# A change to a kernel

A Trainium2 kernel in Tile. Each change is traced through the code before it is run; then its result is given, and at the end why.

## The kernel

This version passes the check below.

~~~python
from contextlib import ExitStack, nullcontext
import numpy as np
import concourse.bass as bass
import concourse.tile as tile
from concourse import mybir
from concourse._compat import with_exitstack
F32 = mybir.dt.float32
F16 = mybir.dt.float16
F8 = mybir.dt.float8e4
I32 = mybir.dt.int32
I8 = mybir.dt.int8
U8 = mybir.dt.uint8
U16 = mybir.dt.uint16
AF = mybir.ActivationFunctionType
ALU = mybir.AluOpType
SIZE = {F32: 4, I32: 4, F16: 2}
PSUM = bass.MemoryType.PSUM
DRAM = bass.MemoryType.DRAM
B, H, L, N = 32, 64, 1024, 64
INTER = 2752
GH, GI = 8, 22
NT = 43
NI = 21
PIECE, ZBYTES = 2048, 66560
DN_CUTS = [(0, 8), (8, 16), (16, 22)]
KSCALE = 64.0
PLACES = {("a", "pair"): 1, ("a", "single"): 2, ("b", "pair"): 3}
MAGIC = 12582912.0
RATES = {"first": (0.5, 4.6), "fill": (1.0, 0.8), "third": 0.5, "convs": 1.9}
HOP, MM, LANDING = 220.0, 215.7, 6000.0
LAG, HEAD_STARTS = 2, [4, 2, 1]
DVE_ROOM, ACT_ROOM = 1200.0, 1500.0
LOG2E = 1.4426950408889634
LN2_HI = 0.693359375
LN2_LO = -2.12194440e-4
TWO_PI = 6.283185307179586
EXPM1 = (0.00139338, 0.00836325, 0.04166646, 0.16666577, 0.5, 1.0)
def split_bits(v, *bits):
    parts = []
    for b in bits:
        e = np.floor(np.log2(abs(v)))
        q = 2.0 ** (e - b + 1)
        p = np.floor(v / q) * q
        parts.append(float(p))
        v -= p
    return parts + [float(np.float32(v))]
C1, C2, C3 = split_bits(TWO_PI, 8, 8)
NCONST = 109
def shape_constants():
    c = np.zeros((128, NCONST), np.float32)
    c[:, 0:32] = np.arange(32)
    c[:, 32:64] = 32 * np.arange(32)
    c[:64, 64], c[64:, 64] = 0.0, -0.25
    c[:64, 65], c[64:, 65] = -0.25, 0.0
    c[:64, 66], c[64:, 66] = 2.0, -2.0
    c[:, 67] = np.array([0, 4] * 64, np.int32).view(np.float32)
    c[:, 76] = 1.0
    c[:, 108] = -64.0
    c[:, 68:76] = np.arange(128)[:, None] + 128 * np.arange(8)[None, :]
    return c
def head_coefficients(nc, side, co, temp, prm, sgn, h0, nh):
    t = lambda n=1: temp([128, n, nh], F32) if n > 1 else temp([128, nh], F32)
    ts, tt, stt = nc.vector.tensor_scalar, nc.vector.tensor_tensor, nc.vector.scalar_tensor_tensor
    gt, gs = side.tensor_tensor, side.tensor_scalar
    hs = slice(h0, h0 + nh)
    wide = lambda a: a.unsqueeze(1).to_broadcast([128, 2, nh])
    def expm1_parts(x):
        n = x.shape[1] if len(x.shape) == 3 else 1
        k, r, q, p2 = t(n), t(n), t(n), t(n)
        ts(k, x, LOG2E, MAGIC, ALU.mult, ALU.add)
        ts(k, k, -MAGIC, None, ALU.add)
        stt(r, k, -LN2_HI, x, ALU.mult, ALU.add)
        stt(r, k, -LN2_LO, r, ALU.mult, ALU.add)
        yield
        ts(p2.bitcast(I32), k, 127.0, 8388608.0, ALU.add, ALU.mult)
        ts(q, r, EXPM1[0], None, ALU.mult)
        for c in EXPM1[1:]:
            stt(q, q, c, r, ALU.add, ALU.mult)
        yield
        return q, p2
    ex = t(2)
    ts(ex, prm[:, 0:2, hs], -87.0, 88.0, ALU.max, ALU.min)
    q, p2 = yield from expm1_parts(ex)
    stt(ex, q, 1.0, p2, ALU.add, ALU.mult)
    ea, dt = ex[:, 0], ex[:, 1]
    aim, c2 = prm[:, 2, hs], prm[:, 3:5, hs]
    na, wh, wl = (co[k][:, hs] for k in ("na", "wh", "wl"))
    w, m = t(), t()
    stt(na, ea, -1.0, dt, ALU.mult, ALU.mult)
    tt(w, aim, dt, ALU.mult)
    yield True
    ts(wh, w, 1.0 / TWO_PI, MAGIC / 8192.0, ALU.mult, ALU.add)
    ts(wh, wh, -MAGIC / 8192.0, None, ALU.add)
    stt(wl, wh, -C1, w, ALU.mult, ALU.add)
    yield
    stt(wl, wh, -C2, wl, ALU.mult, ALU.add)
    stt(wl, wh, -C3, wl, ALU.mult, ALU.add)
    ts(m, wh, MAGIC, -MAGIC, ALU.add, ALU.add)
    tt(wh, wh, m, ALU.subtract)
    ts(wl, wl, 1.0 / TWO_PI, None, ALU.mult)
    yield
    fr, sn, sh = t(), t(), t()
    tt(fr, wh, wl, ALU.add)
    ts(fr, fr, 0.5, -0.5, ALU.min, ALU.max)
    a2, m2, d, p, q2, wri, sd, wa, wb = t(), t(), t(), t(2), t(2), t(2), t(2), t(2), t(2)
    gt(a2, ea, ea, ALU.mult)
    gt(m2, aim, aim, ALU.mult)
    gt(d, a2, m2, ALU.add)
    yield
    gt(p, c2, wide(ea), ALU.mult)
    gt(q2, c2, wide(aim), ALU.mult)
    gt(wri[:, 0], q2[:, 1], p[:, 0], ALU.subtract)
    gt(wri[:, 1], q2[:, 0], p[:, 1], ALU.add)
    yield True
    nc.scalar.activation(sh, fr, AF.Sin, scale=3.1415925)
    nc.scalar.activation(sn, fr, AF.Sin, scale=6.283185)
    nc.vector.reciprocal(d, d)
    gs(sd[:, 0], d, sgn, None, ALU.mult)
    gs(sd[:, 1], d, 2.0, None, ALU.mult)
    yield
    gt(wa, wri, sd, ALU.mult)
    gt(wb[:, 0], wri[:, 1], sd[:, 0], ALU.mult)
    gt(wb[:, 1], wri[:, 0], sd[:, 1], ALU.mult)
    x2 = t()
    ts(x2, na, -87.0, None, ALU.max)
    q, p2 = yield from expm1_parts(x2)
    yield
    em, e = t(), t()
    tt(em, q, p2, ALU.mult)
    stt(e, q, 1.0, p2, ALU.add, ALU.mult)
    stt(em, p2, -1.0, em, ALU.add, ALU.add)
    yield
    cm, n0, n1 = t(), t(), t()
    stt(cm, sh, -2.0, sh, ALU.mult, ALU.mult)
    stt(n0, cm, 1.0, em, ALU.add, ALU.mult)
    tt(n1, e, sn, ALU.mult)
    tt(n0, n0, cm, ALU.add)
    yield
    ab = co["ab"][:, :, hs]
    tt(wa, wa, wide(n0), ALU.mult)
    tt(wb, wb, wide(n1), ALU.mult)
    tt(ab[:, 0], wa[:, 0], wb[:, 0], ALU.add)
    tt(ab[:, 1], wa[:, 1], wb[:, 1], ALU.subtract)
    yield True
def decay_tables(nc, pool, co, cst, h0):
    xd = pool.tile([128, 8, 64], F32, name=f"xd{h0 // 8}", bufs=1, tag=f"xd{h0 // 8 % 4}")
    for h in range(8):
        nc.scalar.activation(xd[:, h, :], cst[:, 0:64], AF.Exp, scale=co["na"][:, h0 + h:h0 + h + 1])
    return xd
def decay_tables_wide(nc, pool, co, cst, h0, nh):
    xd = pool.tile([128, nh, 64], F32, name=f"xw{nh}")
    for h in range(0, nh, 8):
        nc.gpsimd.tensor_tensor(
            xd[:, h:h + 8], co["na"][:, h0 + h:h0 + h + 8].unsqueeze(2).to_broadcast([128, 8, 64]),
            cst[:, 0:64].unsqueeze(1).to_broadcast([128, 8, 64]), ALU.mult)
    yield
    nc.scalar.activation(xd, xd, AF.Exp)
    yield [xd[:, h:h + 8] for h in range(0, nh, 8)]
def phase_tables(nc, side, pool, co, cst, h0, nh):
    ts, tt, stt = nc.vector.tensor_scalar, nc.vector.tensor_tensor, nc.vector.scalar_tensor_tensor
    hs = slice(h0, h0 + nh)
    idx = cst[:, 0:64].unsqueeze(1).to_broadcast([128, nh, 64])
    per = lambda a, n: a[:, hs].unsqueeze(2).to_broadcast([128, nh, n])
    t = lambda name, n: pool.tile([128, nh, n], F32, name=name)
    off1, off2 = cst[:, 64:65], cst[:, 65:66]
    ph, pl = t("ph", 64), t("pl", 64)
    tt(ph, per(co["wh"], 64), idx, ALU.mult)
    yield
    side.tensor_tensor(pl, per(co["wl"], 64), idx, ALU.mult)
    r1, r2 = t("r1", 64), t("r2", 32)
    yield
    ts(r1, ph, off1, MAGIC, ALU.add, ALU.add)
    ts(r2, ph[:, :, 32:], off2, MAGIC, ALU.add, ALU.add)
    yield
    stt(r1, r1, MAGIC, ph, ALU.subtract, ALU.subtract)
    stt(r2, r2, MAGIC, ph[:, :, 32:], ALU.subtract, ALU.subtract)
    yield
    stt(r1, r1, off1, pl, ALU.subtract, ALU.subtract)
    last = stt(r2, r2, off2, pl[:, :, 32:], ALU.subtract, ALU.subtract)
    yield
    for r in (r1, r2):
        nc.scalar.activation(r, r, AF.Sin, scale=3.1415925)
    for r in (r1, r2):
        sq_op = nc.scalar.activation(r, r, AF.Square, scale=1.4142135623730951)
    return r1, r2, sq_op, last
def kernel_factors(nc, pool, co, xd, s1, s2, h0, nh):
    tt, stt = nc.vector.tensor_tensor, nc.vector.scalar_tensor_tensor
    per = lambda a: a[:, h0:h0 + nh].unsqueeze(2).to_broadcast([128, nh, 32])
    t = lambda name: pool.tile([128, 8, 32], F32, name=name, bufs=2)[:, :nh, :]
    e1, e2 = t("e1t"), t("e2t")
    stt(e2, s1[:, :, :32], 1.0, xd[:, :, :32], ALU.subtract, ALU.mult)
    stt(e1, s1[:, :, 32:], 1.0, per(co["ab"][:, 0]), ALU.subtract, ALU.mult)
    yield
    stt(s2, s2, 1.0, per(co["ab"][:, 1]), ALU.subtract, ALU.mult)
    tt(e1, e1, s2, ALU.add)
    last = tt(e1, e1, xd[:, :, 32:], ALU.mult)
    return e1, e2, last
class Later:
    def __init__(self, make, *args):
        self.make, self.args, self.gen = make, args, None
    def __iter__(self):
        return self
    def __next__(self):
        if self.gen is None:
            self.gen = self.make(*self.args)
        return next(self.gen)
class ScratchPool:
    def __init__(self, take):
        self.take = take
    def tile(self, shape, dtype, name, bufs=None):
        return self.take(shape, dtype, name)
def every(gen):
    for _ in gen:
        pass
def section(gen):
    for last in gen:
        if last:
            return
class Core:
    def __init__(self, ctx, tc, io):
        self.tc, self.nc, self.io = tc, tc.nc, io
        pool = lambda name, **k: ctx.enter_context(tc.tile_pool(name=name, **k))
        self.keep = pool("keep", bufs=1)
        self.cv = pool("cv", bufs=2)
        self.fw = pool("fw", bufs=2)
        self.up_stack = ctx.enter_context(ExitStack())
        self.up = self.up_stack.enter_context(tc.tile_pool(name="up", bufs=4, side="right"))
        self.dram = pool("dram", bufs=1, space=DRAM)
        self.ps, self.ps_stack, self.ps_mode = {}, {}, {}
        for place in "ba":
            self.ps_stack[place] = ctx.enter_context(ExitStack())
            self.banks(place, "single" if place == "a" else "pair")
        self.tp = self.td = self.ta = 0.0
        self.forced = True
        self.bank_free = {"a": [], "b": []}
        self.kpad = self.dram.tile([H, 2, 1152], F16, name="kpad")
        self.dm, self.known, self.ready = {}, set(), set()
        self.marks = {}
        self.sg, self.t0, self.us, self.raw = {}, {}, {}, {}
        self.passed, self.loaded, self.fac = {}, {}, {}
        keep = self.keep
        self.w = keep.tile([128, NI, 2, GH, 128], F8, name="w")
        self.wmix = keep.tile([128, GH, 128], F8, name="wmix")
        self.x = [[keep.tile([128, 8, 512], F16, name=f"x{k}{b}") for k in "hl"] for b in range(2)]
        self.ihl = keep.tile([128, 21, 2, 512], F16, name="ihl")
        self.ic = [keep.tile([128, 512], F16, name=f"ic{b}") for b in range(2)]
        self.spill = self.dram.tile([21, 128, 2, 512], F16, name="spill")
        self.zc = self.dram.tile([128, ZBYTES // 128], U8, name="zc")
    def banks(self, place, mode):
        if self.ps_mode.get(place) != mode:
            self.ps_stack[place].close()
            self.ps[place] = self.ps_stack[place].enter_context(self.tc.tile_pool(
                name=f"ps_{place}_{mode}", bufs=PLACES[place, mode], space=PSUM,
                side="left" if place == "a" else "right"))
            self.ps_mode[place] = mode
    def need(self, *keys):
        forced, self.forced = self.forced, True
        while not self.ready.issuperset(keys):
            next(self.unpacking)
        self.forced = forced
    def psum(self, name, place="a"):
        shape = [128, 2 if self.ps_mode[place] == "pair" else 1, 512]
        return self.ps[place].tile(shape, F32, name=name, tag=place)
    def pool_first(self, out, a, b, op):
        with self.tc.high_priority(offset=300):
            self.nc.gpsimd.tensor_tensor(out, a, b, op)
    def dve(self, ns, ready=0.0):
        self.td = max(self.td, ready) + ns
        return self.td
    def act(self, ns, ready=0.0):
        self.ta = max(self.ta, ready) + ns
        return self.ta
    def pe(self, ns, ready=0.0):
        self.tp = max(self.tp, ready) + ns
    def on_dve(self, dve_ns, act_ns):
        ready = self.tp + HOP
        return max(self.td, ready) + dve_ns <= max(self.ta, ready) + act_ns
    def room(self):
        return self.td <= self.tp + DVE_ROOM and self.ta <= self.tp + ACT_ROOM
    def pause(self, ns):
        until = self.tp + ns
        while self.tp < until and not self.forced:
            yield
    def scratch(self, tiles):
        spaces = [[t.rearrange("p g t -> p (g t)") if len(t.shape) == 3 else t.rearrange("p g k t -> p (g k t)"), 0]
                  for t in tiles]
        def take(shape, dt, name=None):
            n = 1
            for d in shape[1:]:
                n *= d
            size = n * SIZE[dt] // 2
            for sp in spaces:
                if sp[1] + size <= sp[0].shape[1]:
                    v = sp[0][:shape[0], sp[1]:sp[1] + size].bitcast(dt)
                    sp[1] += size
                    if len(shape) == 3:
                        v = v.rearrange("p (a b) -> p a b", b=shape[2])
                    elif len(shape) == 4:
                        v = v.rearrange("p (a b c) -> p a b c", b=shape[2], c=shape[3])
                    return v
            raise ValueError(name)
        return take
    def after(self, key):
        return self.tc.issue_after(self.marks[key]) if key in self.marks else nullcontext()
    def mark(self, key, inst):
        self.marks[key] = inst.ins
    def load_params(self, take):
        nc, io = self.nc, self.io
        self.prm = take([128, 5, H], F32)
        nc.sync.dma_start(self.prm, io["prm"])
        self.cst = self.keep.tile([128, NCONST], F32, name="cst")
        nc.sync.dma_start(self.cst, io["cst"])
    def load_small(self):
        nc, io, take = self.nc, self.io, self.take
        self.lens = take([128, B], I32)
        nc.sync.dma_start(self.lens, io["lens"])
        self.sgu = take([128, NT, GH], F16)
        nc.sync.dma_start(self.sgu, io["sgu"])
        self.sdn = take([128, GH, GI], F16)
        nc.sync.dma_start(self.sdn, io["sdn"])
    def zero_points(self, take):
        nc = self.nc
        ts, stt = nc.vector.tensor_scalar, nc.vector.scalar_tensor_tensor
        raw = take([128, ZBYTES // 512], I32)
        nc.sync.dma_start(raw, self.io["zeros"])
        t = take([128, ZBYTES // 512], I32)
        lanes, out = raw.bitcast(U16), t.bitcast(U16)
        ts(out, lanes, 4, 0x0F00, ALU.logical_shift_right, ALU.bitwise_and)
        ts(lanes, lanes, 0x000F, None, ALU.bitwise_and)
        nc.vector.tensor_tensor(out, out, lanes, ALU.bitwise_or)
        ts(out, out, 0x3F3F, None, ALU.bitwise_xor)
        nc.sync.dma_start(self.zc, t.bitcast(U8))
    def masks(self):
        nc = self.nc
        lf = self.take([128, B], F32)
        nc.vector.tensor_copy(lf, self.lens)
        self.mask = self.keep.tile([128, 8, B], F32, name="mask")
        nc.vector.tensor_tensor(
            self.mask,
            self.cst[:, 68:76].unsqueeze(2).to_broadcast([128, 8, B]),
            lf.unsqueeze(1).to_broadcast([128, 8, B]),
            ALU.is_lt,
        )
        nc.vector.tensor_scalar(self.mask, self.mask, 1.0 / KSCALE, None, ALU.mult)
    def scale_ratios(self, s16, nt, g, name, last_factor):
        nc, keep = self.nc, self.keep
        ratio = keep.tile([128, nt, g - 1], F32, name=name + "r")
        last = keep.tile([128, nt], F32, name=name + "l")
        s, z = self.take([128, nt, g], F32), self.take([128, nt, g], F32)
        with self.after("act"):
            nc.scalar.copy(s, s16)
        for t0, t1, p0, p1, f in last_factor:
            nc.scalar.mul(last[p0:p1, t0:t1], s[p0:p1, t0:t1, g - 1], f)
        nc.vector.tensor_scalar(z, s, 0.0, 2.0 ** -60, ALU.is_equal, ALU.mult)
        nc.vector.tensor_tensor(s, s, z, ALU.add)
        for t0 in range(0, nt, 11):
            t1 = min(nt, t0 + 11)
            nc.vector.reciprocal(z[:, t0:t1], s[:, t0:t1])
        nc.vector.tensor_tensor(ratio, s[:, :, : g - 1], z[:, :, 1:], ALU.mult)
        return ratio, last
    def make_kernel(self, pool, h0, nh, place):
        nc = self.nc
        e1, e2 = self.fac[h0]
        q = self.psum("kq", place)[:32, 0, :32 * nh].rearrange("p (h n) -> p h n", n=32)
        nc.tensor.matmul(q, self.cst[0:1, 76:108], self.dm[h0 // 16][:, h0 % 16:h0 % 16 + nh], start=True, stop=False, skip_group_check=True)
        for h in range(nh):
            nc.tensor.matmul(q[:, h, :], e1[:, h, :], e2[:, h, :], start=False, stop=(h == nh - 1),
                             skip_group_check=True)
        kb = pool.tile([32, 2, 8, 32], F16, name="kb", bufs=2)[:, :, :nh, :]
        self.mark("act", nc.scalar.activation(kb[:, 0], q, AF.Copy, scale=KSCALE))
        self.mark(("kb", h0), nc.vector.scalar_tensor_tensor(kb[:, 1], q, KSCALE, kb[:, 0], ALU.mult, ALU.subtract))
        for k in range(2):
            (nc.scalar if h0 < 24 else nc.sync).dma_start(
                self.kpad[h0:h0 + nh, k, 128:].rearrange("h (a b) -> a h b", b=32), kb[:, k])
        self.known.update(range(h0, h0 + nh))
    def taps(self, pool, h0):
        if h0 // 16 not in self.dm:
            dm = pool.tile([1, 16, 32], F32, name="dm") if h0 >= 32 else self.take([1, 16, 32], F32)
            self.nc.sync.dma_start(dm, self.io["dpad"][:, h0:h0 + 16, :])
            self.dm[h0 // 16] = dm
    def tables(self, pool, h0, nh, key=None):
        held = h0 >= 24
        steps = phase_tables(self.nc, self.nc.vector, pool, self.co, self.cst, h0, nh)
        while True:
            try:
                with self.after("dve" if held else key), self.after("act" if held else None):
                    next(steps)
            except StopIteration as done:
                self.tab, sq_op = done.value[:2], done.value[2]
                self.mark(("r", h0), done.value[3])
                break
            self.dve(800)
            yield
        self.mark(("sq", h0), sq_op)
        self.act(5000)
        yield
        yield from self.pause(5000)
    def factors(self, pool, h0, nh, xd):
        steps = kernel_factors(self.nc, pool, self.co, xd, *self.tab, h0, nh)
        while True:
            try:
                with self.after("dve" if h0 >= 24 else None):
                    next(steps)
            except StopIteration as done:
                self.fac[h0] = done.value[:2]
                self.mark(("e", h0), done.value[2])
                break
            self.dve(800)
            yield
        self.dve(800)
        yield
    def decays(self, take, starts):
        steps = decay_tables_wide(self.nc, ScratchPool(take), self.co, self.cst, starts[0], 8 * len(starts))
        next(steps)
        for _ in range(4):
            yield
        with self.after("act"):
            xds = next(steps)
        self.act(2000 * len(xds))
        yield
        yield from self.pause(3000)
        self.xds = dict(zip(starts, xds))
    def conv_fetch(self, k):
        self.raw[k] = [self.take([128, 32 * B], d) for d in (F32, F16, F16)]
        self.us[k] = [r.rearrange("p (c h b) -> p c h b", h=4, b=B) for r in self.raw[k]]
        self.nc.sync.dma_start(self.raw[k][0], self.io["xF"][k])
    def conv_split(self, k, act, dve):
        u, uh, ul = self.us[k]
        with self.after(act):
            self.nc.scalar.copy(uh, u)
        with self.after(dve):
            self.nc.vector.tensor_tensor(ul, u, uh, ALU.subtract)
        self.us[k] = uh, ul
    def conv_load(self, h0):
        nc = self.nc
        u = self.cv.tile([128, 8, 4, B], F32, name="u", bufs=1)
        self.mark("sp", nc.sync.dma_start(u.rearrange("p c h b -> p (c h b)"), self.io["xF"][h0 // 4]))
        uh = self.cv.tile([128, 8, 4, B], F16, name="uh")
        ul = self.cv.tile([128, 8, 4, B], F16, name="ul")
        with self.after("act"):
            nc.scalar.copy(uh, u)
        self.act(1000)
        with self.after("dve"):
            nc.vector.tensor_tensor(ul, u, uh, ALU.subtract)
        self.dve(1200)
        return uh, ul
    def toeplitz(self, h):
        halves = lambda t: t.rearrange("p (k l) -> p k l", k=2)
        if h < 8 or h == 15:
            j = h % 15
            t0 = halves(self.w[:, 5 + 2 * j:7 + 2 * j].rearrange("p i k g w -> p (i k g w)").bitcast(F16))
        elif 11 <= h < 15:
            t0 = halves(self.raw[h - 11][0].bitcast(F16))
        elif 19 <= h < 22:
            t0 = halves(self.raw[h - 18][0].bitcast(F16))
        else:
            t0 = self.cv.tile([128, 2, L], F16, name="t0", bufs=3)
        load = self.nc.sync.dma_start(
            t0, bass.AP(self.kpad.tensor, self.kpad.offset + h * 2304 + 1, ap=[[1, 128], [1152, 2], [1, L]])
        )
        self.mark("sp", load)
        return t0
    def conv_head(self, hh):
        nc = self.nc
        h = hh % 16
        for k in range(hh, hh + 4):
            if k // 4 not in self.us and k < 64 and (k // 16 == hh // 16 or hh >= 32):
                self.us[k // 4] = self.conv_load(4 * (k // 4))
        for k in range(hh, hh + (16 if hh < 16 else 6 if hh < 32 else 3)):
            if k not in self.t0 and (k // 16 == hh // 16 or hh >= 32) and k in self.known:
                self.t0[k] = self.toeplitz(k)
        uh, ul = self.us[hh // 4]
        t0 = self.t0[hh]
        if h % 2 == 0:
            self.cq = self.psum("cq")[:, 0].rearrange("p (c h b) -> p c h b", h=2, b=B)
        q = self.cq
        for d in range(8):
            self.pe(40 * (8 - d))
            for k, (lw, uu) in enumerate(((0, uh), (0, ul), (1, uh))):
                nc.tensor.matmul(
                    q[:, d:, h % 2, :], t0[:, lw, 128 * d:128 * d + 128], uu[:, 0:8 - d, h % 4, :],
                    start=(d == 0 and k == 0 and h % 2 == 0), stop=(d == 7 and k == 2 and h % 2 == 1),
                    skip_group_check=True,
                )
            yield
        if h % 2 == 1:
            ts = slice(32 * (h - 1), 32 * (h + 1))
            y = self.cv.tile([128, 8, 2, B], F32, name="y", bufs=2)
            yv = y.rearrange("p g h b -> p g (h b)")
            xh, xl = self.x[hh // 16 % 2]
            with self.tc.high_priority(offset=100), nullcontext():
                masked = nc.vector.tensor_tensor(y, q, self.mask.unsqueeze(2).to_broadcast([128, 8, 2, B]), ALU.mult)
                self.mark(("y", hh), masked)
                self.mark("dve", masked)
                self.mark("act", nc.scalar.copy(xh[:, :, ts], yv))
                split = nc.vector if h == 15 else nc.gpsimd
                split.tensor_tensor(xl[:, :, ts], yv, xh[:, :, ts], ALU.subtract)
            self.act(570, self.dve(680, self.tp + HOP) + HOP)
    def conv(self, blk):
        for h in range(16):
            yield from self.conv_head(16 * blk + h)
    def unpack(self, dst, src, z0, key, act=False):
        nc = self.nc
        n = dst.shape[1]
        raw = dst.bitcast(U8)
        z = self.up.tile([128, PIECE], U8, name="z")[:, :n]
        with self.after("sp"):
            nc.sync.dma_start(raw, bass.AP(src.tensor, src.offset, ap=[[src.ap[0][0], 64], [0, 2], [1, n]]))
            self.mark("sp", nc.sync.dma_start(z, bass.AP(self.zc.tensor, self.zc.offset + z0, ap=[[0, 128], [1, n]])))
        due = self.tp + LANDING
        yield
        yield from self.pause(due - self.tp)
        with self.after("dve"):
            nc.vector.tensor_scalar(dst.bitcast(U16), dst.bitcast(U16), self.cst[:, 67:68].bitcast(I32), 0x0F0F,
                                    ALU.logical_shift_right, ALU.bitwise_and)
        self.dve(250 + n / 8)
        cuts = list(range(0, n, 1024)) + [n]
        for a, b in zip(cuts, cuts[1:]):
            lanes = dst[:, a:b].bitcast(I32)
            nc.gpsimd.tensor_tensor(lanes, lanes, z[:, a:b].bitcast(I32), ALU.add)
        yield
        yield from self.pause(2800)
        for a, b in zip(cuts, cuts[1:]):
            if act:
                with self.after("act"):
                    nc.scalar.activation(dst[:, a:b], raw[:, a:b], AF.Identity, bias=self.cst[:, 108:109], saturate=False)
            else:
                with self.after("dve"):
                    nc.vector.tensor_scalar(dst[:, a:b], raw[:, a:b], -64.0, None, ALU.add, saturate=False)
                self.dve(250 + (b - a) / 2)
            if b == n:
                self.ready.add(key)
            yield
    def unpack_gu(self, i):
        if i < NI:
            return self.unpack(self.w[:, i].rearrange("p k g w -> p (k g w)"), self.io["qgu"][i], PIECE * i, ("gu", i),
                               act=i < 3)
        return self.unpack(self.wmix.rearrange("p g w -> p (g w)"), self.io["qmix"], PIECE * NI, ("gu", NI))
    def unpack_dn(self, k, part):
        a, b = DN_CUTS[part]
        return self.unpack(self.wd[k][:, a:b].rearrange("p g w -> p (g w)"), self.io[f"qdn{part}"][k],
                           PIECE * NI + 1024 + 256 * (GI * k + a), ("dn", k, part))
    def rescale(self, q, col):
        if self.on_dve(1280, 1090):
            self.mark("dve", self.nc.vector.tensor_scalar(q, q, col, None, ALU.mult))
            return self.dve(1280, self.tp + HOP) + HOP
        self.mark("act", self.nc.scalar.activation(q, q, AF.Copy, scale=col))
        return self.act(1090, self.tp + HOP) + HOP
    def products(self, i, b, v):
        nc = self.nc
        if b == 0:
            hl = self.ihl[:, i]
        else:
            hl = self.fw.tile([128, 2, 512], F16, name="spill", bufs=1)
        nc.scalar.copy(hl[:, 0], v)
        self.act(520, self.td + HOP)
        self.pool_first(hl[:, 1], v, hl[:, 0], ALU.subtract)
        if b == 1:
            nc.gpsimd.dma_start(self.spill[i], hl)
    def rescale_two(self, q, cols):
        if self.on_dve(1240, 1180):
            self.mark("dve", self.nc.vector.tensor_tensor(q, q, cols.to_broadcast([128, 2, 512]), ALU.mult))
            return self.dve(1240, self.tp + HOP) + HOP
        for k in range(2):
            self.mark("act", self.nc.scalar.activation(q[:, k], q[:, k], AF.Copy, scale=cols[:, k]))
        return self.act(1180, self.tp + HOP) + HOP
    def rescale_bank(self, q, col):
        if self.on_dve(680, 620):
            self.mark("dve", self.nc.vector.tensor_scalar(q, q, col, None, ALU.mult))
            return self.dve(680, self.tp + HOP) + HOP
        self.mark("act", self.nc.scalar.activation(q, q, AF.Copy, scale=col))
        return self.act(620, self.tp + HOP) + HOP
    def bank(self, place):
        free = self.bank_free[place]
        return free.pop(0) if free else 0.0
    def gu_one(self, i, b, place):
        nc = self.nc
        self.need(("gu", i))
        q = self.psum("chq", place)
        xh, xl = self.x[b]
        ready = self.bank(place)
        for g in range(GH):
            self.pe(4 * MM, ready)
            for k in range(2):
                lw = self.w[:, i, k, g, :]
                nc.tensor.matmul(q[:, k], lw, xh[:, g, :], start=(g == 0), stop=False, skip_group_check=True)
                nc.tensor.matmul(q[:, k], lw, xl[:, g, :], start=False, stop=(g == GH - 1), skip_group_check=True)
            if g < GH - 1:
                ready = self.rescale_two(q, self.rgu[:, i:i + NI + 1:NI, g:g + 1])
                yield
        sg = self.fw.tile([128, 2, 512], F32, name="sg", tag="sg", bufs=2)[:, 0]
        nc.scalar.activation(sg, q[:, 0], AF.Silu, scale=self.lgu[:, i:i + 1])
        sg_end = self.act(580, self.tp + HOP)
        v = self.fw.tile([128, 2, 512], F32, name="v", bufs=1)[:, 0]
        nc.vector.scalar_tensor_tensor(v, q[:, 1], self.lgu[:, NI + i:NI + i + 1], sg, ALU.mult, ALU.mult)
        self.bank_free[place].append(self.dve(660, sg_end + HOP) + HOP)
        self.products(i, b, v)
        yield
    def gu_pair(self, ct, place):
        nc = self.nc
        self.need(("gu", ct % 21 if ct < 42 else 21))
        q = self.psum("chq", place)
        ready = self.bank(place)
        for g in range(GH):
            self.pe(4 * MM, ready)
            lw = self.wmix[:, g] if ct == 42 else self.w[:, ct % NI, ct // NI, g, :]
            for b, (xh, xl) in enumerate(self.x):
                nc.tensor.matmul(q[:, b], lw, xh[:, g, :], start=(g == 0), stop=False, skip_group_check=True)
                nc.tensor.matmul(q[:, b], lw, xl[:, g, :], start=False, stop=(g == GH - 1), skip_group_check=True)
            if g < GH - 1:
                ready = self.rescale(q, self.rgu[:, ct, g:g + 1])
                yield
        last = self.lgu[:, ct:ct + 1]
        if ct < 21:
            sg = self.fw.tile([128, 2, 512], F32, name="sg", tag="sg", bufs=2)
            nc.scalar.activation(sg, q, AF.Silu, scale=last)
            self.bank_free[place].append(self.act(1130, self.tp + HOP) + HOP)
            self.sg[ct] = sg
        elif ct < 42:
            v = self.fw.tile([128, 2, 512], F32, name="v", bufs=1)
            nc.vector.scalar_tensor_tensor(v, q, last, self.sg.pop(ct - 21), ALU.mult, ALU.mult)
            self.bank_free[place].append(self.dve(1280, self.tp + HOP) + HOP)
            for b in range(2):
                self.products(ct - 21, b, v[:, b])
        else:
            sg = self.fw.tile([128, 2, 512], F32, name="sg", tag="sg", bufs=2)
            v = self.fw.tile([128, 2, 512], F32, name="v", bufs=1)
            lo, hi = slice(0, 64), slice(64, 128)
            nc.scalar.activation(sg[hi], q[lo], AF.Silu, scale=last[lo])
            nc.vector.scalar_tensor_tensor(v[hi], q[hi], last[hi], sg[hi], ALU.mult, ALU.mult)
            self.bank_free[place].append(self.dve(1280, self.act(1130, self.tp + HOP) + HOP) + HOP)
            self.act(1040, self.td + HOP)
            self.dve(1000, self.ta + HOP)
            for b, ic in enumerate(self.ic):
                nc.scalar.copy(ic[hi], v[hi, b])
                nc.vector.tensor_tensor(ic[lo], v[hi, b], ic[hi], ALU.subtract)
        yield
    def dn_pair(self, k, blk, place):
        nc = self.nc
        apart = self.ps_mode[place] == "single"
        if apart:
            qs = [self.psum("chq", place)[:, 0] for _ in range(2)]
        else:
            q = self.psum("chq", place)
            qs = [q[:, j] for j in range(2)]
        ready = [self.bank(place)] * 2
        for g in range(GI):
            while blk % 2 == 1 and g < 21 and not self.loaded.get((blk, min(20, g + LAG))):
                yield
            if g in (0, 8, 16):
                self.need(("dn", k, g // 8))
            for j in range(2):
                self.pe((2 if g < 21 else 1) * MM, ready[j])
                lw = self.wd[k][:, g, 128 * j:128 * j + 128]
                if g < 21:
                    nc.tensor.matmul(qs[j], lw, self.ihl[:, g, 0], start=(g == 0), stop=False, skip_group_check=True)
                    nc.tensor.matmul(qs[j], lw, self.ihl[:, g, 1], start=False, stop=False, skip_group_check=True)
                    if apart:
                        ready[j] = self.rescale_bank(qs[j], self.rdn[:, 2 * k + j, g:g + 1])
                else:
                    nc.tensor.matmul(qs[j], lw, self.ic[blk % 2], start=False, stop=True, skip_group_check=True)
            if g < 21:
                if not apart:
                    ready = [self.rescale_two(q, self.rdn[:, 2 * k:2 * k + 2, g:g + 1])] * 2
                self.passed[blk, g] = self.passed.get((blk, g), 0) + 1
                if blk % 2 == 0 and self.passed[blk, g] == 4:
                    nc.scalar.dma_start(self.ihl[:, g], self.spill[g])
                    self.loaded[blk + 1, g] = True
                yield
        xr = self.res[k] if blk == 3 else self.residual(self.fw, 2 * k, blk)
        take = self.last_o if blk == 3 else lambda shape, dt: self.fw.tile(shape, dt, name="o", bufs=2)
        o = take([128, 2, 512], F16)
        if not apart and self.on_dve(1240, 1380):
            nc.vector.tensor_tensor(o, q, self.ldn[:, 2 * k:2 * k + 2].unsqueeze(2).to_broadcast([128, 2, 512]), ALU.mult)
            free = self.dve(1240, self.tp + HOP)
        else:
            for j in range(2):
                nc.scalar.activation(o[:, j], qs[j], AF.Copy, scale=self.ldn[:, 2 * k + j:2 * k + j + 1])
                free = self.act(690, self.tp + HOP)
        for j in range(2):
            n = 2 * k + j
            (nc.vector if j == 1 else nc.gpsimd).tensor_tensor(xr[:, j], xr[:, j], o[:, j], ALU.add)
            if blk < 3:
                store = nc.gpsimd
            else:
                store = nc.scalar if apart and j == 1 else nc.sync
            store.dma_start(self.io["out"][128 * n:128 * n + 128, 512 * blk:512 * blk + 512], xr[:, j])
        self.dve(1000)
        self.bank_free[place].append(free + HOP)
        yield
    def residual(self, pool, n0, blk):
        rows, cols = slice(128 * n0, 128 * n0 + 256), slice(512 * blk, 512 * blk + 512)
        xr = pool([128, 2, 512], F32) if callable(pool) else pool.tile([128, 2, 512], F32, name="xr", tag="sg", bufs=2)
        self.nc.sync.dma_start(
            xr, self.io["xT"].rearrange("l h b -> l (h b)")[rows, cols].rearrange("(k p) t -> p k t", p=128))
        return xr
def roll(c, items, sides, wide):
    items, active = list(items), []
    used = {"a": 0, "b": 0}
    stage, credit, starts = 0, {}, list(HEAD_STARTS)
    def place(s):
        if used["b"] < PLACES["b", "pair"]:
            return "b"
        if s in wide and used["a"] == 0:
            return "a"
        return None
    def begin():
        nonlocal stage
        where = place(items[0][0]) if items else None
        if where is None:
            return None
        s, make = items.pop(0)
        if s != stage:
            c.forced = True
            for side, _, must in sides.get(stage, ()):
                for _ in side if must else ():
                    pass
            stage, c.forced = s, False
        if where == "a":
            c.banks("a", "single" if s == 7 else "pair")
        used[where] += 1
        active.append([s, make(where), where, 0, 0 if s < 7 or where == "a" else starts.pop(0)])
        return active[-1]
    recent = []
    def round_of():
        if items:
            return list(active)
        resting = recent[-2:] if len(active) > 2 else recent[-1:]
        return [min((a for a in active if a not in resting or len(active) == 1), key=lambda a: a[3] - a[4])]
    while items or active:
        begin()
        for a in round_of():
            recent.append(a)
            a[3] += 1
            try:
                next(a[1])
            except StopIteration:
                active.remove(a)
                used[a[2]] -= 1
                new = begin()
                if new:
                    new[3] += 1
                    next(new[1])
            now = min([o[0] for o in active] + [stage])
            if now not in wide and used["a"] == 0:
                c.banks("a", "single")
            for side, rate, paced in sides.get(now, ()):
                credit[side] = min(credit.get(side, 0.0) + rate, 2.0 if paced is None else 99.0)
                while credit[side] >= 1 and (paced is not None or c.room()):
                    credit[side] -= 1
                    next(side, None)
@with_exitstack
def tile_ssm_ffn(ctx, tc, io):
    nc = tc.nc
    c = Core(ctx, tc, io)
    keep = c.keep
    def drain(gens):
        for u, ahead in zip(gens, gens[2:] + [None, None]):
            for n, _ in enumerate(u):
                if n == 1 and ahead is not None:
                    next(ahead)
                yield
    unpacks = [c.unpack_gu(i) for i in (*range(NI - 1), NI, NI - 1)] + [Later(c.unpack_dn, k, part) for part in range(3) for k in range(4)]
    unpack_it = c.unpacking = drain(unpacks)
    c.take = c.scratch([c.ihl])
    kg_stack = ExitStack()
    kg = kg_stack.enter_context(tc.tile_pool(name="kg", bufs=1))
    take = c.scratch(c.x[1])
    c.load_params(take)
    zero = take([H, 2, 128], F16)
    nc.gpsimd.memset(zero, 0.0)
    warm = take([128, 1], F32)
    nc.vector.memset(warm, 0.0)
    nc.scalar.activation(warm, warm, AF.Exp)
    co = c.co = {k: keep.tile([128, H], F32, name=k) for k in ("wh", "wl", "na")}
    co["ab"] = keep.tile([128, 2, H], F32, name="ab")
    steps = head_coefficients(nc, nc.vector, co, take, c.prm, c.cst[:, 66:67], 0, 32)
    section(steps)
    c.taps(kg, 0)
    c.zero_points(take)
    c.load_small()
    for k in range(2):
        c.conv_fetch(k)
    nc.sync.dma_start(c.kpad[:, :, 0:128], zero)
    next(unpacks[0])
    next(unpacks[1])
    for k in range(2, 4):
        c.conv_fetch(k)
    c.taps(kg, 16)
    xd = [decay_tables(nc, kg, co, c.cst, 0)]
    section(steps)
    section(steps)
    tables = ScratchPool(take)
    def busy(h0, n):
        e1, e2 = (e.rearrange("p h n -> p (h n)") for e in c.fac[h0])
        for _ in range(n):
            nc.tensor.matmul(c.psum("wq", "b")[:, 0, :128], e1, e2, start=True, stop=True)
    for h0, fillers in ((0, 8), (4, 2)):
        every(c.tables(tables, h0, 4, ("e", 0)))
        if h0 == 0:
            with c.after(("sq", 0)):
                xd.append(decay_tables(nc, kg, co, c.cst, 8))
        every(c.factors(kg, h0, 4, xd[0][:, h0:h0 + 4]))
        c.make_kernel(kg, h0, 4, "b")
        for h in range(h0, h0 + 4):
            c.t0[h] = c.toeplitz(h)
        busy(h0, fillers)
    c.conv_split(0, ("sq", 4), ("e", 4))
    every(c.tables(kg, 8, 8, ("r", 4)))
    c.conv_split(1, ("sq", 4), ("r", 8))
    every(c.factors(kg, 8, 8, xd[1]))
    with c.after(("e", 8)):
        c.masks()
    tc.no_sync_barrier()
    def group_24():
        yield from c.tables(kg, 24, 8)
        yield from c.factors(kg, 24, 8, xd[3])
        while c.forced:
            yield
        c.make_kernel(kg, 24, 8, "a")
        yield
        kg_stack.close()
        wdp = ctx.enter_context(tc.tile_pool(name="wdp", bufs=1))
        c.wd = [wdp.tile([128, GI, 256], F8, name=f"wd{k}") for k in range(4)]
        yield
    group_it = group_24()
    def ratios_gu():
        c.rgu, c.lgu = c.scale_ratios(c.sgu, NT, GH, "gu", [
            (0, 21, 0, 128, 1.0), (21, 42, 0, 128, 0.0625), (42, 43, 0, 64, 1.0), (42, 43, 64, 128, 0.0625)])
    def ratios_dn():
        c.rdn, c.ldn = c.scale_ratios(c.sdn, GH, GI, "dn", [(0, 8, 0, 128, 16.0)])
    def kernel_8():
        c.make_kernel(kg, 8, 8, "b")
        for k in (2, 3):
            c.conv_split(k, "act", ("kb", 8))
        with c.after("act"):
            xd.extend(decay_tables(nc, kg, co, c.cst, h0) for h0 in (16, 24))
        steps = c.tables(kg, 16, 8)
        next(steps)
        next(steps)
        with c.after(("kb", 8)):
            every(steps)
        every(c.factors(kg, 16, 8, xd[2]))
    def load_16():
        c.us[4] = c.conv_load(16)
    events = {23: kernel_8, 63: lambda: busy(4, 6), 72: ratios_gu, 87: load_16, 66: lambda: c.make_kernel(kg, 16, 8, "b")}
    for i, _ in enumerate(c.conv(0)):
        if i in events:
            with c.after("dve" if i == 72 else None):
                events[i]()
        if i in (32, 40, 48, 56, 64, 72, 104, 116, 124):
            next(unpack_it)
        if i in (80, 86, 92, 98, 104, 110):
            next(group_it)
    def second():
        with c.after("dve"):
            ratios_dn()
        for h in range(16, 22):
            c.t0[h] = c.toeplitz(h)
        for h in range(16, 32):
            forced, c.forced = c.forced, True
            while h >= 22 and 24 not in c.known:
                next(group_it)
            c.forced = forced
            yield from c.conv_head(h)
    def third():
        tiles = [c.cv.tile([128, 2, L], F16, name="t0", bufs=3) for _ in range(3)]
        small = [c.cv.tile([128, 8, 4, B], F16, name=k) for k in ("uh", "ul", "uh", "ul")]
        take = c.scratch(tiles[:2])
        c.prm = take([128, 5, H], F32)
        nc.sync.dma_start(c.prm, io["prm"])
        for _ in range(4):
            yield
        coefficients = head_coefficients(nc, nc.vector, co, take, c.prm, c.cst[:, 66:67], 32, 32)
        while True:
            with c.after("dve"), c.after("act"):
                if next(coefficients, "end") == "end":
                    break
            c.dve(1000)
            yield
        yield from c.decays(c.scratch(tiles[2:]), (32, 40))
        c.small = ScratchPool(c.scratch(small))
        c.taps(c.small, 32)
        for h0 in (32, 40):
            yield from c.tables(ScratchPool(c.scratch(tiles[:2])), h0, 8)
            yield from c.factors(c.small, h0, 8, c.xds[h0])
    third_it = third()
    def kernel_item(h0):
        def make(where):
            c.forced = True
            while h0 not in c.fac:
                next(third_it)
            c.forced = False
            c.make_kernel(c.small, h0, 8, where)
            yield
            if h0 == 40:
                c.us[8] = c.conv_load(32)
                for h in range(32, 35):
                    c.t0[h] = c.toeplitz(h)
        return make
    def fourth():
        c.forced = True
        every(third_it)
        c.forced = False
        while not c.ready.issuperset(("dn", k, part) for k in range(4) for part in range(3)):
            yield
        c.up_stack.close()
        with tc.tile_pool(name="kg2", bufs=1, side="right") as kg2:
            space = c.x[1]
            yield from c.decays(c.scratch(space[:1]), (48, 56))
            c.taps(kg2, 48)
            for h0 in (48, 56):
                yield from c.tables(ScratchPool(c.scratch(space[1:])), h0, 8)
                yield from c.factors(kg2, h0, 8, c.xds[h0])
                for _ in range(3):
                    yield
                c.make_kernel(kg2, h0, 8, "a")
                yield
    fourth_it = fourth()
    def convs():
        yield from c.conv(2)
        c.forced = True
        c.need(*(("dn", k, part) for k in range(4) for part in range(3)))
        every(fourth_it)
        c.forced = False
        yield from c.conv(3)
    def residuals():
        take = c.scratch(c.x[0])
        c.res = [c.residual(take, n0, 3) for n0 in (0, 2, 4, 6)]
        c.last_o = c.scratch(c.x[1])
        yield
    convs_it = convs()
    second_it = second()
    sides = {
        0: [(unpack_it, RATES["first"][0], None), (group_it, 1.0, None), (second_it, RATES["first"][1], True)],
        1: [(unpack_it, RATES["fill"][0], None), (third_it, RATES["fill"][1], None)],
        2: [(third_it, RATES["third"], None), (unpack_it, RATES["fill"][0], None)],
        3: [(unpack_it, RATES["fill"][0], None), (fourth_it, RATES["fill"][1], None), (convs_it, RATES["convs"], False)],
        4: [(fourth_it, RATES["fill"][1], None), (convs_it, RATES["convs"], True)],
        6: [(residuals(), 1.0, True)],
    }
    def one(s, b):
        return [(s, lambda where, i=i: c.gu_one(i, b, where)) for i in range(4)]
    def pairs(s, i0):
        order = [ct for i in range(i0, 20) for ct in (i, 21 + i)] + [42, 20, 41]
        chains = [(s, lambda where, ct=ct: c.gu_pair(ct, where)) for ct in order]
        if s == 2:
            for at, h0 in ((33, 40), (29, 32)):
                chains.insert(at, (s, kernel_item(h0)))
        return chains
    def down(s, blk):
        return [(s, lambda where, k=k: c.dn_pair(k, blk, where)) for k in range(4)]
    items = one(0, 0) + one(1, 1) + pairs(2, 4) + down(3, 0) + down(4, 1) + pairs(5, 0) + down(6, 2) + down(7, 3)
    c.td, c.ta = min(c.td, c.tp), min(c.ta, c.tp)
    c.forced = False
    roll(c, items, sides, (1, 2, 5, 6, 7))
def layout(x, itok_B_8_3872, L0_cond_log_dt, L0_cond_C, L0_cond_log_A_real, L0_cond_A_imag, L0_cond_D,
           L0_ffn_gate_qweight, L0_ffn_gate_scales, L0_ffn_gate_zeros, L0_ffn_up_qweight, L0_ffn_up_scales,
           L0_ffn_up_zeros, L0_ffn_down_qweight, L0_ffn_down_scales, L0_ffn_down_zeros):
    A = np.asarray
    xt = A(x).transpose(2, 1, 0)
    C = A(L0_cond_C)
    log_dt = np.broadcast_to(A(L0_cond_log_dt)[None, :], (N, H))
    prm = np.stack([A(L0_cond_log_A_real).T, log_dt, A(L0_cond_A_imag).T, C[:, :, 0].T, C[:, :, 1].T], 1)
    dpad = np.zeros((1, H, 32), np.float32)
    dpad[0, :, 0] = A(L0_cond_D)
    gs, us, ds = A(L0_ffn_gate_scales), A(L0_ffn_up_scales), A(L0_ffn_down_scales)
    cols = np.concatenate([gs[:, :2688], us[:, :2688], gs[:, 2688:], us[:, 2688:]], 1)
    def byte_rows(q):
        return np.ascontiguousarray(q).view(np.uint8).reshape(*q.shape, 4).transpose(0, 2, 1).reshape(-1, q.shape[1])
    def zero_bytes(z):
        return np.ascontiguousarray(z).view(np.uint8)
    qgu = np.stack([byte_rows(A(q)) for q in (L0_ffn_gate_qweight, L0_ffn_up_qweight)], 0).reshape(2, GH, 64, INTER)
    qdn = byte_rows(A(L0_ffn_down_qweight))
    qdn = np.concatenate([qdn, qdn[-32:]], 0).reshape(GI, 64, 4, 256)
    zgu = np.stack([zero_bytes(A(z)) for z in (L0_ffn_gate_zeros, L0_ffn_up_zeros)], 0)
    zdn = zero_bytes(A(L0_ffn_down_zeros)).reshape(GI, 4, 128)
    zeros = np.concatenate([
        zgu[:, :, :1344].reshape(2, GH, NI, 64).transpose(2, 0, 1, 3).ravel(),
        zgu[:, :, 1344:].transpose(1, 0, 2).ravel(), zdn.transpose(1, 0, 2).ravel()])
    io = {
        "xT": xt,
        "xF": xt.reshape(8, 128, 16, 4 * B)[:, ::-1].transpose(2, 1, 0, 3).reshape(16, 128, 32 * B),
        "prm": np.concatenate([prm, prm], 0),
        "cst": shape_constants(),
        "dpad": dpad,
        "lens": np.broadcast_to(A(itok_B_8_3872)[None, :], (128, B)),
        "sgu": cols.reshape(GH, NT, 128).transpose(2, 1, 0),
        "sdn": ds.reshape(GI, 8, 128).transpose(2, 1, 0),
        "zeros": np.ascontiguousarray(np.repeat(zeros, 2).reshape(128, ZBYTES // 128)).view(np.int32),
        "qgu": qgu[..., :2688].reshape(2, GH, 64, NI, 128).transpose(3, 2, 0, 1, 4).reshape(NI, 64, PIECE),
        "qmix": qgu[..., 2688:].transpose(2, 1, 0, 3).reshape(64, PIECE // 2),
        **{f"qdn{i}": qdn[a:b].transpose(2, 1, 0, 3).reshape(4, 64, 256 * (b - a)) for i, (a, b) in enumerate(DN_CUTS)},
    }
    return {k: np.ascontiguousarray(v) for k, v in io.items()}
def kernel(**inputs):
    import concourse.bacc as bacc
    from concourse.bass_utils import run_bass_kernel_spmd
    arrays = layout(**inputs)
    nc = bacc.Bacc("TRN2", target_bir_lowering=False, num_devices=1)
    io = {k: nc.dram_tensor(k, v.shape, mybir.dt.from_np(v.dtype), kind="ExternalInput").ap()
          for k, v in arrays.items()}
    io["out"] = nc.dram_tensor("out", (L, H * B), F32, kind="ExternalOutput").ap()
    with tile.TileContext(nc) as tc:
        tile_ssm_ffn(tc, io)
    r = run_bass_kernel_spmd(nc, [arrays], core_ids=[0])
    out = r.results[0]["out"].reshape(L, H, B)
    return np.ascontiguousarray(out.transpose(2, 1, 0))
~~~

## The check

Each version is built for the chip and then run in the instruction-level simulator with its race detector on. The run must end, and the outputs must be finite and agree with the reference within bounds. A version can fail by a data race, a semaphore race, a deadlock, NaN or inf, wrong values, a read of memory that it has not written, or a refusal by the build. The simulator fills memory that was never written with NaN and refuses most reads of bytes that still belong to an earlier tile. Tile gives a tile its slot at its first write; tiles of one tag take their slots in the order in which the code first writes them, while other ready work may be reordered; a deadlock over slots is found when the kernel is built.

## Change 1, to the kernel above

~~~diff
--- before.py
+++ after.py
@@ -368,6 +368,7 @@
                              skip_group_check=True)
         kb = pool.tile([32, 2, 8, 32], F16, name="kb", bufs=2)[:, :, :nh, :]
         self.mark("act", nc.scalar.activation(kb[:, 0], q, AF.Copy, scale=KSCALE))
+        self.marks["kh", h0] = self.marks["act"]
         self.mark(("kb", h0), nc.vector.scalar_tensor_tensor(kb[:, 1], q, KSCALE, kb[:, 0], ALU.mult, ALU.subtract))
         for k in range(2):
             (nc.scalar if h0 < 24 else nc.sync).dma_start(
@@ -787,28 +788,26 @@
     for k in range(2, 4):
         c.conv_fetch(k)
     c.taps(kg, 16)
-    xd = [decay_tables(nc, kg, co, c.cst, 0)]
+    xd = [decay_tables(nc, kg, co, c.cst, h0) for h0 in (0, 8)]
     section(steps)
     section(steps)
     tables = ScratchPool(take)
     def busy(h0, n):
-        e1, e2 = (e.rearrange("p h n -> p (h n)") for e in c.fac[h0])
+        e1, e2 = (e[:, :4].rearrange("p h n -> p (h n)") for e in c.fac[h0])
         for _ in range(n):
             nc.tensor.matmul(c.psum("wq", "b")[:, 0, :128], e1, e2, start=True, stop=True)
-    for h0, fillers in ((0, 8), (4, 2)):
-        every(c.tables(tables, h0, 4, ("e", 0)))
-        if h0 == 0:
-            with c.after(("sq", 0)):
-                xd.append(decay_tables(nc, kg, co, c.cst, 8))
-        every(c.factors(kg, h0, 4, xd[0][:, h0:h0 + 4]))
-        c.make_kernel(kg, h0, 4, "b")
-        for h in range(h0, h0 + 4):
-            c.t0[h] = c.toeplitz(h)
-        busy(h0, fillers)
-    c.conv_split(0, ("sq", 4), ("e", 4))
-    every(c.tables(kg, 8, 8, ("r", 4)))
-    c.conv_split(1, ("sq", 4), ("r", 8))
+    every(c.tables(tables, 0, 8))
+    every(c.factors(kg, 0, 8, xd[0]))
+    c.make_kernel(kg, 0, 8, "b")
+    for h in range(8):
+        c.t0[h] = c.toeplitz(h)
+    busy(0, 8)
+    c.conv_split(0, ("sq", 0), ("r", 8))
+    every(c.tables(kg, 8, 8, ("r", 0)))
     every(c.factors(kg, 8, 8, xd[1]))
+    c.make_kernel(kg, 8, 8, "b")
+    busy(0, 2)
+    c.conv_split(1, ("sq", 8), ("e", 8))
     with c.after(("e", 8)):
         c.masks()
     tc.no_sync_barrier()
@@ -829,11 +828,10 @@
             (0, 21, 0, 128, 1.0), (21, 42, 0, 128, 0.0625), (42, 43, 0, 64, 1.0), (42, 43, 64, 128, 0.0625)])
     def ratios_dn():
         c.rdn, c.ldn = c.scale_ratios(c.sdn, GH, GI, "dn", [(0, 8, 0, 128, 16.0)])
-    def kernel_8():
-        c.make_kernel(kg, 8, 8, "b")
+    def tables_16():
         for k in (2, 3):
-            c.conv_split(k, "act", ("kb", 8))
-        with c.after("act"):
+            c.conv_split(k, ("kh", 8), ("kb", 8))
+        with c.after(("kh", 8)):
             xd.extend(decay_tables(nc, kg, co, c.cst, h0) for h0 in (16, 24))
         steps = c.tables(kg, 16, 8)
         next(steps)
@@ -843,7 +841,7 @@
         every(c.factors(kg, 16, 8, xd[2]))
     def load_16():
         c.us[4] = c.conv_load(16)
-    events = {23: kernel_8, 63: lambda: busy(4, 6), 72: ratios_gu, 87: load_16, 66: lambda: c.make_kernel(kg, 16, 8, "b")}
+    events = {7: tables_16, 72: ratios_gu, 87: load_16, 62: lambda: c.make_kernel(kg, 16, 8, "b")}
     for i, _ in enumerate(c.conv(0)):
         if i in events:
             with c.after("dve" if i == 72 else None):
~~~

### Trace

1. Diff inventory, in order.
 - `make_kernel`: a new mark key `("kh", h0)` aliases the ScalarE copy; no buffer is touched.
 - `xd`: tables for heads 0 and 8 are built together (kg tags xd0, xd1).
 - `busy`: slices `e[:, :4]`, giving 128 columns.
 - Preamble: the two 4-head rounds become one 8-head round in scratch (`c.x[1]`), then tables, factors and `make_kernel(kg, 8, 8, "b")` run before the conv. `conv_split(0)` and `conv_split(1)` get new keys.
 - `kernel_8` becomes `tables_16`: it loses `make_kernel`, and its splits of 2 and 3 use the `("kh", 8)` and `("kb", 8)` keys.
 - Events: 23 becomes 7, 63 is removed, and `make_kernel(16)` moves from 66 to 62.

2. Does the scratch on `c.x[1]` still fit? Each space has 4096 fp16 units. `prm` takes 640, `zero` 256, `warm` 2, the head coefficients 2560, and the zero points 2 x 260 = 520. The sum is 3978, all in the first space. The 8-head tables take 1024 + 1024 + 1024 + 512 = 3584, which fit the second. The two old 4-head rounds also totalled 2 x 1792 = 3584.

3. Are the inputs of the first tables written? `decay_tables` needs `co["na"]`, set in the first `section(steps)` for heads 0 to 31. `wh`, `wl` and `ab` are complete after the third section. Both xd tables follow the first section, so every read has its writer.

4. Do the factor slots hold? `e1t` and `e2t` have bufs=2, and the writes are now for heads 0, 8, 16, 24. `busy(0, 8)` and `busy(0, 2)` read `fac[0]` before `factors(16)` is traced, so slot 0 is released by matmuls already ahead on TensorE. The removed `busy(4, 6)` took with it the last reader of `fac[4]`. The slice keeps 4 x 32 = 128 adjacent columns, legal for the [128, 128] fp32 matmul.

5. Is the 8-head `make_kernel` legal? `q` is 32 x 256 fp32, 1 KiB of a 2 KiB bank. The `start=True` matmul covers all 8 heads, and the later ones accumulate. The `kb` shape and the DMA form match those used for group 8. `self.marks["act"]` is set on the preceding line, so the `kh` alias exists.

6. Mark keys: `conv_split(0, ("sq", 0), ("r", 8))` is traced before `("r", 8)` is marked. `after` then returns `nullcontext()`, so only an issue-order preference is lost. `("sq", 8)`, `("e", 8)` and `("kb", 8)` are all marked before use.

7. What does moving `make_kernel(8)` change? It runs `self.known.update(range(h0, h0 + nh))`, so heads 8 to 15 are known before `c.conv(0)` starts. `conv_head(0)` runs `for k in range(hh, hh + (16 if hh < 16 ...` and loads each `k` that is known and not in `self.t0`. On the first trip `t0` holds 0 to 7, so `toeplitz(8)` to `toeplitz(15)` are all issued before head 0's first matmul. Formerly `known` gained 8 to 15 at i = 23, the last step of head 2, so those loads came at the start of head 3.

8. Where do these loads land?
 - Heads 8, 9, 10: `cv` tag t0, three slots, free.
 - Heads 11, 12: `self.raw[0][0]` and `self.raw[1][0]`, whose splits are traced before the conv. These are safe.
 - Head 13: `self.raw[2][0]`; head 14: `self.raw[3][0]`.
 - Head 15: `j = h % 15` = 0, so `self.w[:, 5:7]`, which is head 0's Toeplitz tile.

9. Head 15: can its load pass under head 0's reads? The write is traced before the matmuls of `conv_head(0)`, and those matmuls read `t0 = self.t0[hh]`, the same bytes. Tile orders accesses by trace order, so the matmuls wait for the later DMA and use head 15's kernel for head 0. This is ordered, with no race, and head 0's result is finite but wrong.

10. Heads 13 and 14: who still needs `raw[2][0]` and `raw[3][0]`? `conv_split(2)` and `conv_split(3)` read them as fp32 `u`, in `tables_16` at i = 7, the last yield of head 0. That is after `toeplitz(13)` and `toeplitz(14)` were traced. The input x for heads 8 to 15 is therefore replaced by fp16 Toeplitz pairs read as fp32. All 8 KiB per partition is written, so this is no unwritten read.

11. What do those values look like? `nc.scalar.copy(uh, u)` casts fp32 to fp16. The high half-word is an fp16 tap times 64. Bits of 2.0 (0x4000) read as about 2, but 8.0 (0x4800) reads as about 2^17 and 64 (0x5400) as about 2^41. Tap 0 includes `D` times `KSCALE`; it sits at l = 127 - p, an odd index and hence the high half on even partitions. Any `D` of order one therefore gives fp32 values far above fp16's 65504.

12. Consequence: `uh` overflows to inf and `ul = u - uh` becomes -inf. The matmul multiplies these by taps, including the padded zeros, which gives NaN. The mask multiply does not remove NaN, so the output is spoiled. The size of `D` is not printed, nor is any saturation of a default cast; the Trainium skill does not say whether an fp16 cast clamps. With tiny taps or a clamping cast the result would be finite and wrong.

13. Remaining places: `tables_16` at i = 7 uses `xd[2]` and `xd[3]` after extending the list. `make_kernel(16)` at 62 follows its factors. No slot cycle appears: t0 slots 8 to 10 are released by their heads before heads 16 to 18.

14. Weighing: the overwrites in steps 9 and 10 hold on every schedule because they follow trace order, so no race or hang is expected. Wrong data is certain. Because the overwritten x reaches an fp16 cast with huge magnitudes, inf and then NaN are expected to turn up, with finite wrong values as the alternative.

Verdict before the run: it produces NaN or inf (chance of passing: 2 in 100).

### Result

The version produced NaN or inf.

~~~text
NonfiniteError: ihl_82 has 640 nonfinite elements, 0.48828125%
~~~

## Trying a fix

Steps 9, 10 and 12 found it: 640 at 0.48828125% implies 131072 elements, 128 x 1024, likely a `uh` that `c.take` cut from `ihl`. Loads 13 to 15 must be traced after `tables_16` and head 0's matmuls; delaying the lookahead to head 1 covers all three.

~~~diff
--- before.py
+++ after.py
@@ -468,5 +468,5 @@
             if k // 4 not in self.us and k < 64 and (k // 16 == hh // 16 or hh >= 32):
                 self.us[k // 4] = self.conv_load(4 * (k // 4))
-        for k in range(hh, hh + (16 if hh < 16 else 6 if hh < 32 else 3)):
+        for k in range(hh, hh + (16 if 0 < hh < 16 else 6 if hh < 32 else 3)):
             if k not in self.t0 and (k // 16 == hh // 16 or hh >= 32) and k in self.known:
                 self.t0[k] = self.toeplitz(k)
~~~

At head 0 the range ends at 5, and heads 0 to 7 are already in `t0`, so nothing loads. Event 7 then traces both splits, and head 1 traces loads 8 to 15 after them and after head 0's matmuls. No tile or space is added, and the three `cv` slots serve heads 8 to 10 as before. The remaining risk is a race in the rearranged preamble that the NaN hid. Chance of passing: 86 in 100.

The patched version passed the check.

The run confirms that the held-back lookahead suffices and that no second fault shows in the rearranged preamble; the patched version was not run on a chip. The patch cures the fault and keeps every line of the change. It gives up loading heads 8 to 12 before head 0's matmuls, which was safe. Tracing `conv_split(2)` and `conv_split(3)` before the conv would mend heads 13 and 14, but not head 15.

## Why change 1 failed

Dependencies follow the traced order, as the code sets it: a load traced before a buffer's last intended reader makes that reader take the new bytes, with every wait in place. Before the change `make_kernel(kg, 8, 8, "b")` ran at event 23, in `kernel_8`, ahead of both splits. `self.known` therefore released the loads only at head 3, after the splits and head 0's matmuls. A chip would also compute from the overwritten x; not run.

The trace in hindsight. Steps 7, 10 and 11 decided it for the nonfinite values. Step 13 is loose on one point, without effect on the verdict: `tables_16` reads only `xd[2]`, and `xd[3]` is read later, in `group_24`. Step 12's doubts about the size of the taps and a clamping cast rested on values not printed; the result likely settles both for the simulator, though the message names no operation. Its later NaN through the matmul was not needed, since the message names the `ihl` view. Step 9's second fault, head 15 over head 0's tile in `self.w[:, 5:7]`, follows from the code but is not shown by the message; it is absent from the patched version: head 15 is loaded at head 1, when all of head 0's matmuls are already traced.

To carry over. When a producer that fills a "known" set moves earlier, list every load it unlocks and check that each buffer those loads reuse has had its last reader traced first.
